# A change to a kernel

A Trainium2 kernel in Tile for eight cores. Each change is traced through the code before it is run; then its result is given, and at the end why.

## The inputs

From the reference program:

~~~python
kernel_name = 'mk_adaln_attn_ffn_d1_seqx_r4_7d7228'
~~~

The reference program's inputs, by name, type and shape, before any split over the cores:

~~~text
x: bfloat16 [4, 512, 256]
cond_512: bfloat16 [4, 128]
L0_cond_down_project: bfloat16 [256, 64]
L0_cond_down_gamma: bfloat16 [128, 64]
L0_cond_down_beta: bfloat16 [128, 64]
L0_cond_up_project: bfloat16 [64, 256]
L0_cond_up_gamma: bfloat16 [128, 256]
L0_cond_up_beta: bfloat16 [128, 256]
L0_attn_Wp: bfloat16 [256, 40]
L0_attn_bp: bfloat16 [40]
L0_attn_Wv: bfloat16 [256, 256]
L0_attn_Wo: bfloat16 [256, 256]
L0_cond2_W_dec: bfloat16 [128, 7710]
L0_cond2_b_dec: bfloat16 [7710]
L0_cond2_V: bfloat16 [30, 256]
L0_ffn_gate_w: bfloat16 [8, 256]
L0_ffn_expert_w: bfloat16 [8, 256, 256]
~~~

## The kernel

This version passes the check below.

~~~python
import numpy as np
import ml_dtypes
import concourse.bass as bass
import concourse.tile as tile
from concourse import mybir
from concourse.replica_groups import get_cc_xor_peer_info
BF = mybir.dt.bfloat16
F32 = mybir.dt.float32
U32 = mybir.dt.uint32
ACT = mybir.ActivationFunctionType
ALU = mybir.AluOpType
AX = mybir.AxisListType
NEG = -30000.0
ARMS = 128
def input_shard_spec():
    return {
        "x": (("core_a", "core_b"), None, None),
        "L0_ffn_expert_w": (("core_a", "core_b", "hbm"), None, None),
    }
def _features():
    a = np.zeros((128, 4, 128), np.float32)
    for g in range(4):
        for hh in range(2):
            h = 2 * g + hh
            f = 0
            for depth in range(1, 6):
                for node in range(1 << depth):
                    for j in range(depth):
                        bit = (node >> (depth - 1 - j)) & 1
                        row = h * 5 + j + (0 if bit else 40)
                        a[row, g, hh * 64 + f] = 1.0
                    f += 1
    return a.reshape(128, 512)
def _masks():
    i = np.arange(128)[:, None]
    j = np.arange(128)[None, :]
    out = np.zeros((128, 2, 2, 128), np.float32)
    for h in range(2):
        out[:, h, 0, :] = np.where(j <= i, 0.0, NEG)
        out[:, h, 1, :] = np.where((j <= i) if h else (j < i), 0.0, NEG)
    return out.reshape(128, 512)
def kernel(tc, ins, outs):
    nc = tc.nc
    bf = ml_dtypes.bfloat16
    x, cond = ins["x"], ins["cond_512"]
    out = outs[0]
    iota = np.arange(8, dtype=np.float32)[None, :].repeat(128, 0)
    spread_cols = np.zeros((128, 128), np.float32)
    for n in range(72):
        spread_cols[n if n < 32 else n - 16 if n < 64 else n - 32, n] = 1.0
    cst_np = np.concatenate([_features(), _masks(), iota, spread_cols], axis=1)
    idn_d = nc.inline_tensor(np.eye(128, dtype=np.float32).astype(bf), name="idn_d")
    cst_d = nc.inline_tensor(cst_np.astype(bf), name="cst_d")
    with (
        tc.sbuf_pool(name="w", bufs=1) as W,
        tc.sbuf_pool(name="pt", bufs=8) as PTP,
        tc.sbuf_pool(name="sm", bufs=4) as SM,
        tc.sbuf_pool(name="mx", bufs=16) as MX,
        tc.psum_pool(name="pa", bufs=3) as PA,
        tc.psum_pool(name="pb", bufs=2) as PB,
        tc.psum_pool(name="px", bufs=1) as PX,
        tc.psum_pool(name="pc", bufs=2) as PC,
    ):
        def pa(shape, dt=F32):
            return PA.tile(shape, dt, name="pa_t", tag="pa_t")
        def px(shape, dt=F32):
            return PX.tile(shape, dt, name="px_t", tag="px_t")
        def pb(shape, dt=F32):
            return PB.tile(shape, dt, name="pb_t", tag="pb_t")
        def pc(shape, dt=F32):
            return PC.tile(shape, dt, name="ctx", tag="ctx")
        with tc.manual_schedule():
            nc.scalar.preload_act_table_set("natural_log_exp_and_others")
            x_sb = W.tile([128, 2, 2, 256], BF, name="x_sb")
            xv = x[0].rearrange("(hf p par) d -> p hf par d", hf=2, par=2)
            ident_t = W.tile([128, 128], BF, name="ident_t")
            ident = ident_t[:]
            cT = W.tile([128, 4], BF, name="cT")
            gd = W.tile([128, 2, 64], BF, name="gd")
            dp = W.tile([128, 2, 64], BF, name="dp")
            wc = W.tile([128, 2, 336], BF, name="wc")
            gu = W.tile([128, 2, 256], BF, name="gu")
            up = W.tile([128, 256], BF, name="up")
            bpt = W.tile([80, 1], BF, name="bpt")
            feat = W.tile([80, 512], BF, name="feat")
            cst = W.tile([128, 648], BF, name="cst")
            wd = W.tile([128, 1088], BF, name="wd")
            we = W.tile([128, 2, 256], BF, name="we")
            vg = W.tile([128, 256], BF, name="vg")
            bd = W.tile([128, 188], BF, name="bd")
            wo = W.tile([128, 2, 256], BF, name="wo")
            V = nc.vector
            S = nc.scalar
            P = nc.gpsimd
            SP = nc.sync
            T = nc.tensor
            junk = W.tile([128, 512], BF, name="junk")
            def flat(k):
                return ins[k].rearrange("(t p) h -> p t h", p=128)
            V.memset(junk[:], 0.0)
            V.memset(vg[:], 0.0)
            V.memset(wd[:, 990:1088], 0.0)
            SP.dma_start(out=dp[:], in_=flat("L0_cond_down_project"))
            S.dma_start(out=cT[:], in_=cond.rearrange("b c -> c b"))
            SP.dma_start(out=x_sb[:, 0], in_=xv[:, 0])
            S.dma_start(out=ident, in_=idn_d[:, :])
            SP.dma_start(out=gu[:, 1, :], in_=ins["L0_cond_up_beta"][:, :])
            S.dma_start(out=up[0:64, :], in_=ins["L0_cond_up_project"][:, :])
            SP.dma_start(out=wc[:, :, 0:40], in_=flat("L0_attn_Wp"))
            SP.dma_start(out=x_sb[:, 1], in_=xv[:, 1])
            P.dma_start(out=gd[:, 0, :], in_=ins["L0_cond_down_gamma"][:, :])
            P.dma_start(out=gd[:, 1, :], in_=ins["L0_cond_down_beta"][:, :])
            P.dma_start(out=gu[:, 0, :], in_=ins["L0_cond_up_gamma"][:, :])
            bpv = ins["L0_attn_bp"].rearrange("(p o) -> p o", o=1)
            P.dma_start(out=bpt[0:40, :], in_=bpv)
            P.dma_start(out=bpt[40:80, :], in_=bpv)
            P.dma_start(out=vg[0:30, :], in_=ins["L0_cond2_V"][:, :])
            P.dma_start(out=vg[32:40, :], in_=ins["L0_ffn_gate_w"][:, :])
            P.dma_start(out=wd[:, 960:990], in_=ins["L0_cond2_W_dec"][:, 7680:7710])
            SP.dma_start(out=wc[:, :, 80:336], in_=flat("L0_attn_Wv"))
            SP.dma_start(out=feat[:], in_=cst_d[0:80, 0:512])
            SP.dma_start(out=we[:], in_=ins["L0_ffn_expert_w"][0].rearrange("(t p) h -> p t h", p=128))
            pid_a = S.partition_id()
            wdv = ins["L0_cond2_W_dec"][:, 0:7680].rearrange("m (j i k) -> m j i k", j=2, k=30)
            S.dma_start(out=wd[:, 0:960].rearrange("m (j i k) -> m j i k", j=2, k=30), in_=wdv[:, :, bass.ds(pid_a * 16, 16), :])
            SP.dma_start(out=cst[:], in_=cst_d[:, 512:1160])
            pid_s = SP.partition_id()
            bdv = ins["L0_cond2_b_dec"][0:7680].rearrange("(j i k) -> i j k", j=2, k=30)
            V.memset(bd[:], 0.0)
            SP.dma_start(out=bd[0:16, 0:60].rearrange("i (j k) -> i j k", j=2), in_=bdv[bass.ds(pid_s * 16, 16), :, :])
            P.dma_start(out=bd[0:1, 60:90], in_=ins["L0_cond2_b_dec"][7680:7710].rearrange("(o k) -> o k", o=1))
            SP.dma_start(out=wo[:], in_=flat("L0_attn_Wo"))
            iot = cst[:, 512:520]
            idp = cst[:, 520:648]
            pid_v = V.partition_id()
            bsel = V.snap(pid_v // 2)
            hsel = V.snap(pid_v % 2)
            wdb = W.tile([128, 2, 128], BF, name="wdb")
            V.memset(wdb[:, :, 64:128], 0.0)
            V.memset(up[64:128, :], 0.0)
            ones = W.tile([128, 128], BF, name="ones")
            V.memset(ones[:], 1.0)
            mk = W.tile([128, 512], BF, name="mk")
            V.memset(mk[:, 0:256], 0.0)
            sgn = W.tile([80, 1], F32, name="sgn")
            V.memset(sgn[:], -1.0)
            V.memset(sgn[0:40], 1.0)
            uul = W.tile([128, 40], BF, name="uul")
            V.memset(uul[:], 0.0)
            vgT = W.tile([128, 2, 128], BF, name="vgT")
            V.memset(vgT[:, :, 72:128], 0.0)
            isx = W.tile([128, 40], BF, name="isx")
            V.memset(isx[:], 0.0)
            va = W.tile([128, 4, 8, 33], BF, name="va")
            V.memset(va[:, :, :, 32:33], 1.0)
            uT = W.tile([128, 4, 160], BF, name="uT")
            V.memset(uT[:], 0.0)
            qz = W.tile([128, 2, 4, 2, 128], BF, name="qz")
            V.memset(qz[:, 1], 0.0)
            P.memset(qz[:, 0], 0.0)
            pid_g = P.partition_id()
            wrm = pc([128, 512])
            def warm(n, cols=512):
                for _ in range(n):
                    T.matmul(wrm[:, 0:cols], lhsT=junk[:, 0:128], rhs=junk[:, 0:cols], start=True, stop=True)
            xT = W.tile([128, 2, 4, 128], BF, name="xT")
            def transpose_x(hf, copies=(V.tensor_copy, S.copy)):
                for dt, pp in ((0, pa), (1, pb)):
                    p = pp([128, 2, 128], BF)
                    for t in range(2):
                        T.transpose(p[:, t], x_sb[:, hf, t, dt * 128 : dt * 128 + 128], ident)
                    copies[dt](xT[:, dt, 2 * hf : 2 * hf + 2], p[:])
            def xTs(dt, hf):
                return xT[:, dt, 2 * hf : 2 * hf + 2].rearrange("p t q -> p (t q)")
            act = W.tile([128, 4, 128], BF, name="act")
            actf = act[:].rearrange("p t q -> p (t q)")
            zv = W.tile([80, 2, 256], F32, name="zv")
            ze = W.tile([80, 2, 256], F32, name="ze")
            lp = W.tile([80, 2, 256], BF, name="lp")
            def down(hf):
                p = pa([128, 256])
                for dt in range(2):
                    T.matmul(p[:], lhsT=wdb[:, dt], rhs=xTs(dt, hf), start=dt == 0, stop=dt == 1)
                return p
            def path_x(hf):
                zp = pa([128, 256])
                for dt in range(2):
                    T.matmul(zp[0:80], lhsT=wc[:, dt, 0:80], rhs=xTs(dt, hf), start=dt == 0, stop=False)
                return zp
            def path_act(hf, zp):
                T.matmul(zp[0:80], lhsT=ww[:, 0:80], rhs=actf[:, hf * 256 : hf * 256 + 256], start=False, stop=True)
                V.tensor_scalar(zv[:, hf], zp[0:80], bias[:], -40.0, ALU.add, ALU.max)
            def exp_path(hf):
                S.activation(ze[:, hf], zv[:, hf], ACT.Exp, scale=-1.0)
            def log_path(hf):
                S.activation(lp[:, hf], ze[:, hf], ACT.Ln, bias=1.0)
            c_col = W.tile([128, 1], BF, name="c_col")
            wdn = W.tile([128, 2, 64], F32, name="wdn")
            ug = W.tile([128, 2], F32, name="ug")
            ub = W.tile([128, 2], BF, name="ub")
            upT = W.tile([128, 2, 128], BF, name="upT")
            wg = W.tile([128, 2, 336], BF, name="wg")
            bias = W.tile([80, 1], F32, name="bias")
            def up_weights(n0, n1):
                p = pb([128, n1 - n0])
                for dt in range(2):
                    T.matmul(p[:], lhsT=ub[:, dt : dt + 1].broadcast_to([128, 128]), rhs=wc[:, dt, n0:n1], start=dt == 0, stop=False)
                for dt in range(2):
                    T.matmul(p[:], lhsT=upT[:, dt], rhs=wg[:, dt, n0:n1], start=False, stop=dt == 1)
                V.tensor_copy(ww[:, n0:n1], p[:])
            ww = W.tile([128, 336], BF, name="ww")
            def values_x(hf, p, tt):
                for dt in range(2):
                    T.matmul(p[:, tt], lhsT=xT[:, dt, 2 * hf + tt], rhs=wc[:, dt, 80:336], start=tt + dt == 0, stop=False, skip_group_check=True)
            def values_act(hf, p, tt):
                T.matmul(p[:, tt], lhsT=act[:, 2 * hf + tt], rhs=ww[:, 80:336], start=False, stop=True, skip_group_check=True)
            def values_out(hf, p, copy):
                copy(va[:, 2 * hf : 2 * hf + 2, :, 0:32], p[:].rearrange("p t (h e) -> p t h e", h=8))
            fs = [W.tile([128, 4, 2, 128], BF, name=f"f{hf}") for hf in range(2)]
            def features(hf, gp, copies=True, pool=pa):
                p = pool([128, 2, 256])
                for gg in range(2):
                    g = 2 * gp + gg
                    T.matmul(p[:, gg], lhsT=feat[:, g * 128 : g * 128 + 128], rhs=lp[:, hf], start=True, stop=True)
                S.activation(fs[hf][:, 2 * gp : 2 * gp + 2].rearrange("p g t q -> p g (t q)"), p[:], ACT.Exp, scale=-1.0)
                if copies:
                    queries(hf, gp, P.tensor_copy, hsel_g)
            def queries(hf, gp, copy, sel):
                for hh in range(2):
                    r = hh * 64
                    copy(
                        qz[r : r + 62, hf, 2 * gp : 2 * gp + 2, hh], fs[hf][r : r + 62, 2 * gp : 2 * gp + 2, bass.ds(sel, 1), :].rearrange("p g o q -> p (g o) q")
                    )
            hsel_g = P.snap(pid_g % 2)
            weT = W.tile([128, 2, 2, 128], BF, name="weT")
            bb = W.tile([16, 2, 416], BF, name="bb")
            def gate_basis():
                p = px([128, 2, 72])
                for ht in range(2):
                    T.matmul(p[:, ht], lhsT=vg[:, ht * 128 : ht * 128 + 128], rhs=idp[:, 0:72], start=ht == 0, stop=True, skip_group_check=True)
                V.tensor_copy(vgT[:, :, 0:72], p[:])
            def gate_project():
                p = px([128, 8])
                for ht in range(2):
                    T.matmul(p[:], lhsT=vgT[:, ht], rhs=vgT[:, ht, 64:72], start=ht == 0, stop=ht == 1)
                S.copy(isx[0:30, 32:40], p[0:30])
            def expert_transpose():
                p = px([128, 2, 2, 128], BF)
                for ht in range(2):
                    for ft in range(2):
                        T.transpose(p[:, ht, ft], we[:, ft, ht * 128 : ht * 128 + 128], ident)
                V.tensor_copy(weT[:], p[:])
            def decode_u(p, i0, i1):
                for i in range(i0, min(i1, 32)):
                    T.matmul(p[:, i, :], lhsT=wd[:, 30 * i : 30 * i + 128], rhs=cT[:], start=i == 0, stop=False, skip_group_check=True)
                if i1 > 32:
                    T.matmul(p[:, 32, 0:1], lhsT=wd[:, 960:1088], rhs=c_col[:], start=False, stop=False, skip_group_check=True)
            def decode_bias(p):
                for jj in range(2):
                    T.matmul(
                        p[:, 16 * jj : 16 * jj + 16, :], lhsT=bd[:, 30 * jj : 30 * jj + 128], rhs=ident[:, 0:16].unsqueeze(2).broadcast_to([128, 16, 4]),
                        start=False, stop=False, skip_group_check=True,
                    )
                T.matmul(p[:, 32, :], lhsT=bd[:, 60:188], rhs=ident[:, 0:1].broadcast_to([128, 4]), start=False, stop=True, skip_group_check=True)
                V.tensor_copy(uT[:, :, 0:33], p[:].rearrange("k i b -> k b i"))
            def finish_u():
                p = px([128, 9, 40])
                for j in range(2):
                    for b in range(4):
                        T.matmul(p[:, 4 * j + b], lhsT=uT[:, b, 16 * j : 16 * j + 128], rhs=isx[:], start=j + b == 0, stop=True, skip_group_check=True)
                T.matmul(p[:, 8], lhsT=uT[:, 0, 32:160], rhs=isx[:], start=False, stop=True, skip_group_check=True)
                S.copy(bb[:, :, 0:160].rearrange("p j (b k) -> p j b k", b=4), p[0:16, 0:8].rearrange("p (j b) k -> p j b k", j=2))
                S.copy(uul[0:1, :], p[0:1, 8])
            def finish_g():
                p = pc([128, 256])
                for ht in range(2):
                    T.matmul(p[:], lhsT=vgT[:, ht], rhs=weT[:, ht].rearrange("p a b -> p (a b)"), start=ht == 0, stop=False)
                T.matmul(p[:], lhsT=idp, rhs=vg[:], start=False, stop=True)
                for j in range(2):
                    S.copy(bb[:, j, 160:416], p[32 * j : 32 * j + 16])
            warm(5)
            V.tensor_copy(c_col[:], cT[:, bass.ds(bsel, 1)])
            warm(2, 128)
            pg0 = pb([128, 64])
            T.matmul(pg0[:], lhsT=c_col[:].broadcast_to([128, 128]), rhs=gd[:, 0], start=True, stop=True)
            warm(1, 256)
            pg1 = px([128, 64])
            T.matmul(pg1[:], lhsT=c_col[:].broadcast_to([128, 128]), rhs=gd[:, 1], start=True, stop=True)
            V.tensor_tensor(wdn[:], dp[:], pg0[:].unsqueeze(1).broadcast_to([128, 2, 64]), ALU.mult)
            V.tensor_tensor(wdb[:, :, 0:64], wdn[:], pg1[:].unsqueeze(1).broadcast_to([128, 2, 64]), ALU.add)
            transpose_x(0)
            pq = px([128, 2, 2])
            for k in range(2):
                for dt in range(2):
                    T.matmul(pq[:, k, dt : dt + 1], lhsT=gu[:, k, dt * 128 : dt * 128 + 128], rhs=c_col[:], start=True, stop=True)
            V.tensor_copy(ug[:], pq[:, 0])
            V.tensor_copy(ub[:], pq[:, 1])
            V.tensor_scalar(wc[:, :, 40:80], wc[:, :, 0:40], -1.0, None, ALU.mult)
            for dt in range(2):
                V.tensor_scalar(wg[:, dt, 0:80], wc[:, dt, 0:80], ug[:, dt : dt + 1], None, ALU.mult)
            warm(1, 256)
            pu = pb([128, 2, 128], BF)
            for dt in range(2):
                T.transpose(pu[:, dt, :], up[:, dt * 128 : dt * 128 + 128], ident)
            S.copy(upT[:], pu[:])
            d0 = down(0)
            S.activation(actf[:, 0:256], d0[:], ACT.Relu)
            z0 = path_x(0)
            up_weights(0, 80)
            transpose_x(1, (S.copy, V.tensor_copy))
            V.tensor_tensor(bias[:], bpt[:], sgn[:], ALU.mult)
            for dt in range(2):
                P.tensor_scalar(wg[:, dt, 80:336], wc[:, dt, 80:336], ug[:, dt : dt + 1], 0.0, ALU.mult, ALU.add)
            xo = W.tile([128, 2, 256], BF, name="xo")
            P.tensor_copy(xo[:].unsqueeze(2), x_sb[:, :, bass.ds(hsel_g, 1), :])
            xTo = W.tile([128, 2, 2, 128], BF, name="xTo")
            for hf in range(2):
                P.tensor_copy(xTo[:, :, hf], xT[:, :, 2 * hf : 2 * hf + 2][:, :, bass.ds(hsel_g, 1)].rearrange("p d o q -> p (d o) q"))
            path_act(0, z0)
            d1 = down(1)
            S.activation(actf[:, 256:512], d1[:], ACT.Relu)
            z1 = path_x(1)
            v0 = pc([128, 2, 256])
            values_x(0, v0, 0)
            exp_path(0)
            log_path(0)
            path_act(1, z1)
            exp_path(1)
            up_weights(80, 336)
            expert_transpose()
            V.tensor_copy(mk[:, 256:512].unsqueeze(1), cst[:, 0:512].rearrange("p (h k) -> p h k", h=2)[:, bass.ds(hsel, 1)])
            V.tensor_copy(isx[0:30, 0:32], ident[0:30, 0:32])
            features(0, 0, False)
            log_path(1)
            features(0, 1, False)
            values_x(0, v0, 1)
            for tt in range(2):
                values_act(0, v0, tt)
            values_out(0, v0, S.copy)
            hsel_a = S.snap(pid_a % 2)
            bbr = W.tile([128, 2, 416], BF, name="bbr")
            recvs = [W.tile([128, 4, 2, 256], BF, name=f"recv{qt}") for qt in range(2)]
            with tc.collective(replica_groups=[list(range(8))], shared_outs=[bbr[:], recvs[0][:], recvs[1][:]], sems=3) as cc:
                st = {}
                ctxs = {}
                def ctx_tile(qt, half):
                    if (qt, half) not in ctxs:
                        ctxs[qt, half] = PC.tile([128, 8 if qt == 0 else 4, 33], F32, name="ctx", tag="ctx")
                        if qt == 0:
                            ctxs[0, 1] = ctxs[0, 0]
                    return ctxs[qt, half]
                def score(qt, g, by, heads=(0, 1)):
                    if qt == 0:
                        p = pa([128, 2, 256])
                        for hh in range(2):
                            T.matmul(p[:, hh], lhsT=qz[:, 0, g, hh], rhs=fs[0][:, g].rearrange("p t q -> p (t q)"), start=True, stop=True)
                        ss = {0: p[:, 0], 1: p[:, 1]}
                    else:
                        ss = {}
                        for hh in heads:
                            p = pa([128, 512])
                            for hf in range(2):
                                T.matmul(p[:, hf * 256 : hf * 256 + 256], lhsT=qz[:, 1, g, hh], rhs=fs[hf][:, g].rearrange("p t q -> p (t q)"), start=True, stop=True)
                            ss[hh] = p[:]
                    m0 = 256 if qt == 0 else 0
                    for hh in heads:
                        mx = MX.tile([128, 1], F32, name="mx")
                        jk = PTP.tile([128, 512], BF, name="jk")
                        V.tensor_tensor_reduce(out=jk[:, m0:512], in0=ss[hh], in1=mk[:, m0:512], scale=-0.2, scalar=1e30, op0=ALU.add, op1=ALU.min, accum_out=mx[:])
                        st["jk", qt, g, hh] = jk, mx
                    for hh in heads:
                        if by[hh] is not None:
                            shift(qt, g, hh, by[hh])
                def shift(qt, g, hh, by):
                    jk, mx = st["jk", qt, g, hh]
                    m0 = 256 if qt == 0 else 0
                    jm = st[qt, g, hh] = PTP.tile([128, 512], BF, name="jm")
                    by.tensor_scalar(jm[:, m0:512], jk[:, m0:512], -1.0, mx[:], ALU.mult, ALU.add)
                def probs(qt, g, hh=None):
                    tp = pb([128, 4, 128])
                    pt = PTP.tile([128, 4, 128], BF, name="pt")
                    hs = range(2) if hh is None else (hh,)
                    n = 4 // len(hs)
                    for i, h in enumerate(hs):
                        jm = st[qt, g, h]
                        for t in range(n):
                            k = 128 * (4 - n + t)
                            T.matmul(tp[:, i * n + t], lhsT=jm[:, k : k + 128], rhs=ident, start=i + t == 0, stop=True, skip_group_check=True)
                    S.activation(pt[:], tp[:], ACT.Exp)
                    for i, h in enumerate(hs):
                        st["pt", qt, g, h] = pt[:, i * n : i * n + n]
                def context(qt, g, hs=(0, 1)):
                    ctx = ctx_tile(qt, g // 2)
                    first = g == 0 or (qt == 1 and g == 2)
                    n = 2 + 2 * qt
                    for hh in hs:
                        pt = st.pop(("pt", qt, g, hh))
                        h = 2 * g + hh - (4 * (g // 2) if qt else 0)
                        for t in range(n):
                            T.matmul(
                                ctx[:, h], lhsT=pt[:, t], rhs=va[:, t, 2 * g + hh], start=first and hh + t == 0, stop=t == n - 1, skip_group_check=True
                            )
                VC, SC = V.tensor_copy, S.copy
                uu = W.tile([128, 2, 40], BF, name="uu")
                wou = W.tile([128, 2, 40], BF, name="wou")
                woT = W.tile([128, 2, 2, 128], BF, name="woT")
                def wo_transpose():
                    p = pc([128, 2, 2, 128], BF)
                    for dt in range(2):
                        for ct in range(2):
                            T.transpose(p[:, dt, ct], wo[:, ct, dt * 128 : dt * 128 + 128], ident)
                    S.copy(woT[:], p[:])
                def gather_u(pp):
                    p = pp([128, 2, 40])
                    for ct in range(2):
                        for dt in range(2):
                            T.matmul(p[:, ct], lhsT=woT[:, dt, ct], rhs=uu[:, dt], start=dt == 0, stop=dt == 1)
                    S.copy(wou[:], p[:])
                def normalize(qt, ct, steps="rm"):
                    ctx = ctx_tile(qt, ct)
                    n = 8 if qt == 0 else 4
                    if "r" in steps:
                        rec = st["rec", qt, ct] = SM.tile([128, n], F32, name="rec")
                        V.reciprocal(rec[:], ctx[:, :, 32])
                    if "m" in steps:
                        ctn = SM.tile([128, n, 32], BF, name="ctn")
                        V.tensor_tensor(ctn[:], ctx[:, :, 0:32], st["rec", qt, ct][:].unsqueeze(2).broadcast_to([128, n, 32]), ALU.mult)
                        for i in range(n // 4):
                            st["ctn", qt, ct + i] = ctn[:, 4 * i : 4 * i + 4]
                def turn(qt, cts, pp, copy):
                    p = pp([128, len(cts), 128], BF)
                    cxT = SM.tile([128, len(cts), 128], BF, name="cxT")
                    for i, ct in enumerate(cts):
                        T.transpose(p[:, i], st["ctn", qt, ct].rearrange("p h e -> p (h e)"), ident)
                        st["cxT", qt, ct] = cxT[:, i]
                    copy(cxT[:], p[:])
                def scores_x(qt, pp):
                    c0 = 32 * qt
                    zs = st["zs", qt] = pp([128, 40 - c0])
                    T.matmul(zs[:], lhsT=ones[:], rhs=uul[:, c0:40], start=True, stop=False)
                    for dt in range(2):
                        T.matmul(zs[:], lhsT=xTo[:, dt, qt], rhs=uu[:, dt, c0:40], start=False, stop=False)
                def scores_ctx(qt, ct):
                    T.matmul(st["zs", qt][:], lhsT=st["cxT", qt, ct], rhs=wou[:, ct, 32 * qt : 40], start=False, stop=ct == 1)
                reps = W.tile([128, 5, 2, 8, 16], BF, name="reps")
                def spread(i, a):
                    for j in range(2):
                        P.tensor_copy(reps[:, i, j], a[:, 16 * j : 16 * j + 16].unsqueeze(1).broadcast_to([128, 8, 16]))
                def rep(i, j):
                    return reps[:, i, j].rearrange("p e k -> p (e k)")
                def basis_x(qt, pp):
                    zr = st["zr", qt] = pp([128, 2, 128])
                    for j in range(2):
                        T.matmul(zr[:, j], lhsT=rep(4, j), rhs=ones[:], start=j == 0, stop=False, skip_group_check=True)
                        for dt in range(2):
                            T.matmul(zr[:, j], lhsT=rep(dt, j), rhs=xTo[:, dt, qt], start=False, stop=False, skip_group_check=True)
                def basis_ctx(qt, ct):
                    zr = st["zr", qt]
                    for j in range(2):
                        T.matmul(zr[:, j], lhsT=rep(2 + ct, j), rhs=st["cxT", qt, ct], start=False, stop=ct == 1, skip_group_check=True)
                    if ct == 1:
                        zrs = st["zrs", qt] = SM.tile([128, 2, 128], BF, name="zrs")
                        S.copy(zrs[:], zr[:])
                def out_x(qt, po):
                    st["po", qt] = po
                    for i, p in enumerate(po):
                        n = 256 // len(po)
                        T.matmul(p[:], lhsT=ident, rhs=xo[:, qt, i * n : i * n + n], start=True, stop=False)
                def out_ctx(qt, ct):
                    for i, p in enumerate(st["po", qt]):
                        n = 256 // len(st["po", qt])
                        T.matmul(p[:], lhsT=st["cxT", qt, ct], rhs=wo[:, ct, i * n : i * n + n], start=False, stop=False)
                def choose(qt, steps="tie"):
                    zs = st["zs", qt]
                    gate = zs[:, 32 - 32 * qt : 40 - 32 * qt]
                    if "t" in steps:
                        top = st["top", qt] = SM.tile([128, 8], F32, name="top")
                        V.max(top[:], gate)
                    if "i" in steps:
                        idx = st["idx", qt] = SM.tile([128, 8], U32, name="idx")
                        V.max_index(idx[:], st["top", qt][:], gate)
                    if "z" in steps:
                        zz = st["zz", qt] = SM.tile([128, 2, 8, 16], BF, name="zz")
                        V.tensor_tensor(
                            zz[:], st["eq"][:].unsqueeze(1).unsqueeze(3).broadcast_to([128, 2, 8, 16]),
                            zs[:, 0:32].rearrange("p (j k) -> p j k", j=2).unsqueeze(2).broadcast_to([128, 2, 8, 16]), ALU.mult,
                        )
                    if "e" in steps:
                        idx = st["idx", qt]
                        if qt == 0:
                            eq = st["eq"] = SM.tile([128, 8], BF, name="eq")
                            V.tensor_tensor(eq[:], iot, idx[:, 0:1].broadcast_to([128, 8]), ALU.is_equal)
                        else:
                            eq = st["zz", qt] = SM.tile([128, 8, 16], BF, name="eqw")
                            V.tensor_tensor(eq[:], iot.unsqueeze(2).broadcast_to([128, 8, 16]), idx[:, 0:1].unsqueeze(2).broadcast_to([128, 8, 16]), ALU.is_equal)
                def turn_zz(qt, pp):
                    n = 2 - qt
                    p = pp([128, n, 128], BF)
                    for j in range(n):
                        src = st["zz", qt][:, j] if qt == 0 else st["zz", qt][:]
                        T.transpose(p[:, j], src.rearrange("p e k -> p (e k)"), ident)
                    zzT = st["zzT", qt] = SM.tile([128, 2, 128], BF, name="zzT")
                    if qt == 0:
                        V.tensor_copy(zzT[:], p[:])
                    else:
                        V.tensor_tensor(zzT[:], st["zrs", qt][:], p[:].broadcast_to([128, 2, 128]), ALU.mult)
                def expert(qt):
                    zzT, po = st["zzT", qt], st["po", qt]
                    n = 256 // len(po)
                    for i, p in enumerate(po):
                        for j in range(2):
                            T.matmul(p[:], lhsT=zzT[:, j], rhs=bbr[:, j, 160 + i * n : 160 + i * n + n], start=False, stop=j == 1)
                        ((SC,) if qt == 0 else (VC, SC))[i](recvs[qt][:, 0, 0, i * n : i * n + n], p[:])
                ov = out.rearrange("b (q p par) d -> p b q par d", q=2, par=2)
                def send(qt):
                    recv = recvs[qt]
                    for arm in tc.SwitchCoreId([mybir.EngineType.Pool, mybir.EngineType.SP], n=ARMS):
                        r = arm.logical % 8
                        if r:
                            to = get_cc_xor_peer_info(arm.logical, r, node_id_4=arm.node_id_4)
                            mask, n, m = to.peer_dma_mask, 0, 0
                            for e in range(16):
                                if mask >> e & 1 and n < 8:
                                    m |= 1 << e
                                    n += 1
                            cc.remote_dma(
                                recv[:, r // 2, r % 2, :], recv[:, 0, 0, :], remote_sem=cc.sems[1 + qt],
                                pid=to.peer_pid, routing_id=to.peer_routing_id, dma_engine_mask=m,
                            )
                        else:
                            cc.wait_inc(cc.sems[1 + qt], 7 * 8, acquire=[recv[:]])
                            nc.sync.dma_start(out=ov[:, :, qt], in_=recv[:])
                VC, SC = V.tensor_copy, S.copy
                VV, PP, NN = (V, V), (P, P), (None, None)
                queries(0, 0, VC, hsel)
                gate_basis()
                pd = pc([128, 33, 4])
                decode_u(pd, 0, 9)
                score(0, 0, NN)
                features(1, 0, False, pb)
                gate_project()
                queries(0, 1, P.tensor_copy, hsel_g)
                shift(0, 0, 0, V)
                shift(0, 0, 1, V)
                score(0, 1, NN)
                features(1, 1, False, pb)
                queries(1, 0, P.tensor_copy, hsel_g)
                decode_u(pd, 9, 33)
                decode_bias(pd)
                queries(1, 1, SC, hsel_a)
                shift(0, 1, 0, P)
                shift(0, 1, 1, V)
                score(0, 2, PP)
                probs(0, 0)
                finish_u()
                score(0, 3, PP)
                score(1, 0, PP, (0,))
                probs(0, 1)
                score(1, 0, PP, (1,))
                finish_g()
                inc = cc.remote_dma_broadcast_einops(
                    bbr[:].rearrange("p j f -> p (j f)"), bb[:].rearrange("p j f -> p (j f)"), remote_sem=cc.sems[0], repeat="R p f -> S (R p) f"
                )
                probs(0, 2)
                score(1, 1, PP, (0,))
                wo_transpose()
                probs(0, 3)
                score(1, 1, PP, (1,))
                context(0, 0)
                score(1, 2, PP, (0,))
                probs(1, 0, 0)
                context(0, 1)
                cc.wait_inc(cc.sems[0], inc, acquire=[bbr[:]])
                V.tensor_copy(uu[:], bbr[:, :, bass.ds(bsel * 40, 40)])
                score(1, 2, PP, (1,))
                probs(1, 0, 1)
                context(0, 2)
                score(1, 3, NN, (0,))
                probs(1, 1, 0)
                gather_u(px)
                score(1, 3, NN, (1,))
                probs(1, 1, 1)
                context(0, 3)
                shift(1, 3, 0, V)
                normalize(0, 0, "r")
                shift(1, 3, 1, V)
                normalize(0, 0, "m")
                v1 = px([128, 2, 256])
                probs(1, 2, 0)
                values_x(1, v1, 0)
                values_act(1, v1, 0)
                probs(1, 2, 1)
                values_x(1, v1, 1)
                values_act(1, v1, 1)
                values_out(1, v1, VC)
                spread(4, uul)
                for dt in range(2):
                    spread(dt, uu[:, dt])
                for dt in range(2):
                    spread(2 + dt, wou[:, dt])
                probs(1, 3, 0)
                probs(1, 3, 1)
                turn(0, (0, 1), pa, VC)
                scores_x(0, px)
                context(1, 0)
                context(1, 1)
                scores_ctx(0, 0)
                scores_ctx(0, 1)
                normalize(1, 0, "r")
                choose(0, "t")
                normalize(1, 0, "m")
                choose(0, "i")
                context(1, 2)
                context(1, 3, (0,))
                context(1, 3, (1,))
                choose(0, "e")
                normalize(1, 1, "r")
                choose(0, "z")
                normalize(1, 1, "m")
                out_x(0, [pb([128, 256])])
                turn(1, (0,), pa, SC)
                basis_x(1, pa)
                turn_zz(0, px)
                turn(1, (1,), pb, SC)
                out_ctx(0, 0)
                out_ctx(0, 1)
                scores_x(1, pa)
                scores_ctx(1, 0)
                basis_ctx(1, 0)
                scores_ctx(1, 1)
                expert(0)
                send(0)
                choose(1)
                basis_ctx(1, 1)
                po1 = [pa([128, 128]), pc([128, 128])]
                out_x(1, po1)
                out_ctx(1, 0)
                turn_zz(1, px)
                out_ctx(1, 1)
                expert(1)
                send(1)
~~~

## The check

Each version is built for the chip and then run in the instruction-level simulator with its race detector on. The run must end, and the outputs must be finite and agree with the reference within bounds. A version can fail by a data race, a semaphore race, a deadlock, NaN or inf, wrong values, a read of memory that it has not written, or a refusal by the build. The simulator fills memory that was never written with NaN and refuses most reads of bytes that still belong to an earlier tile. Tile gives a tile its slot at its first write; tiles of one tag take their slots in the order in which the code first writes them, while other ready work may be reordered; a deadlock over slots is found when the kernel is built. The race detector takes semaphore waits and drains, with what follows from them, as order. Queue order serves between TensorE's matmuls and transposes, except in the row-tile case below; on another engine it does not order a compute instruction's write after an earlier compute instruction's read, whatever the distance. It also counts as data races, when nothing orders them, two engines on one PSUM bank and 32-partition quadrant, reads included; two matmuls from different row tiles of one tiling mode into one bank and quadrant; and two Pool instructions in which different Q7 cores both read or both write the same 16 partitions, the cores being counted from each operand's start partition. A wait on an engine's compute instruction covers its earlier compute instructions. Most reads of SBUF or PSUM bytes last written under another tensor's name are refused, padding included.

## Change 1, to the kernel above

~~~diff
--- before.py
+++ after.py
@@ -12,6 +12,7 @@
 AX = mybir.AxisListType
 NEG = -30000.0
 ARMS = 128
+EXP40 = float(np.exp(40.0))
 def input_shard_spec():
     return {
         "x": (("core_a", "core_b"), None, None),
@@ -104,13 +105,13 @@
             S.dma_start(out=cT[:], in_=cond.rearrange("b c -> c b"))
             SP.dma_start(out=x_sb[:, 0], in_=xv[:, 0])
             S.dma_start(out=ident, in_=idn_d[:, :])
-            SP.dma_start(out=gu[:, 1, :], in_=ins["L0_cond_up_beta"][:, :])
             S.dma_start(out=up[0:64, :], in_=ins["L0_cond_up_project"][:, :])
             SP.dma_start(out=wc[:, :, 0:40], in_=flat("L0_attn_Wp"))
             SP.dma_start(out=x_sb[:, 1], in_=xv[:, 1])
             P.dma_start(out=gd[:, 0, :], in_=ins["L0_cond_down_gamma"][:, :])
             P.dma_start(out=gd[:, 1, :], in_=ins["L0_cond_down_beta"][:, :])
             P.dma_start(out=gu[:, 0, :], in_=ins["L0_cond_up_gamma"][:, :])
+            P.dma_start(out=gu[:, 1, :], in_=ins["L0_cond_up_beta"][:, :])
             bpv = ins["L0_attn_bp"].rearrange("(p o) -> p o", o=1)
             P.dma_start(out=bpt[0:40, :], in_=bpv)
             P.dma_start(out=bpt[40:80, :], in_=bpv)
@@ -119,11 +120,11 @@
             P.dma_start(out=wd[:, 960:990], in_=ins["L0_cond2_W_dec"][:, 7680:7710])
             SP.dma_start(out=wc[:, :, 80:336], in_=flat("L0_attn_Wv"))
             SP.dma_start(out=feat[:], in_=cst_d[0:80, 0:512])
+            SP.dma_start(out=cst[:], in_=cst_d[:, 512:1160])
             SP.dma_start(out=we[:], in_=ins["L0_ffn_expert_w"][0].rearrange("(t p) h -> p t h", p=128))
             pid_a = S.partition_id()
             wdv = ins["L0_cond2_W_dec"][:, 0:7680].rearrange("m (j i k) -> m j i k", j=2, k=30)
             S.dma_start(out=wd[:, 0:960].rearrange("m (j i k) -> m j i k", j=2, k=30), in_=wdv[:, :, bass.ds(pid_a * 16, 16), :])
-            SP.dma_start(out=cst[:], in_=cst_d[:, 512:1160])
             pid_s = SP.partition_id()
             bdv = ins["L0_cond2_b_dec"][0:7680].rearrange("(j i k) -> i j k", j=2, k=30)
             V.memset(bd[:], 0.0)
@@ -143,8 +144,8 @@
             mk = W.tile([128, 512], BF, name="mk")
             V.memset(mk[:, 0:256], 0.0)
             sgn = W.tile([80, 1], F32, name="sgn")
-            V.memset(sgn[:], -1.0)
-            V.memset(sgn[0:40], 1.0)
+            V.memset(sgn[:], 1.0)
+            V.memset(sgn[0:40], -1.0)
             uul = W.tile([128, 40], BF, name="uul")
             V.memset(uul[:], 0.0)
             vgT = W.tile([128, 2, 128], BF, name="vgT")
@@ -189,9 +190,8 @@
                 return zp
             def path_act(hf, zp):
                 T.matmul(zp[0:80], lhsT=ww[:, 0:80], rhs=actf[:, hf * 256 : hf * 256 + 256], start=False, stop=True)
-                V.tensor_scalar(zv[:, hf], zp[0:80], bias[:], -40.0, ALU.add, ALU.max)
-            def exp_path(hf):
-                S.activation(ze[:, hf], zv[:, hf], ACT.Exp, scale=-1.0)
+                S.activation(zv[:, hf], zp[0:80], ACT.Exp, bias=bias[:], scale=-1.0)
+                V.tensor_scalar(ze[:, hf], zv[:, hf], EXP40, None, ALU.min)
             def log_path(hf):
                 S.activation(lp[:, hf], ze[:, hf], ACT.Ln, bias=1.0)
             c_col = W.tile([128, 1], BF, name="c_col")
@@ -225,12 +225,15 @@
                 S.activation(fs[hf][:, 2 * gp : 2 * gp + 2].rearrange("p g t q -> p g (t q)"), p[:], ACT.Exp, scale=-1.0)
                 if copies:
                     queries(hf, gp, P.tensor_copy, hsel_g)
-            def queries(hf, gp, copy, sel):
+            def features1(hf, g, pool):
+                p = pool([128, 256])
+                T.matmul(p[:], lhsT=feat[:, g * 128 : g * 128 + 128], rhs=lp[:, hf], start=True, stop=True)
+                S.activation(fs[hf][:, g].rearrange("p t q -> p (t q)"), p[:], ACT.Exp, scale=-1.0)
+            def queries(hf, gp, copy, sel, gs=(0, 2)):
                 for hh in range(2):
                     r = hh * 64
-                    copy(
-                        qz[r : r + 62, hf, 2 * gp : 2 * gp + 2, hh], fs[hf][r : r + 62, 2 * gp : 2 * gp + 2, bass.ds(sel, 1), :].rearrange("p g o q -> p (g o) q")
-                    )
+                    a, b = 2 * gp + gs[0], 2 * gp + gs[1]
+                    copy(qz[r : r + 62, hf, a:b, hh], fs[hf][r : r + 62, a:b, bass.ds(sel, 1), :].rearrange("p g o q -> p (g o) q"))
             hsel_g = P.snap(pid_g % 2)
             weT = W.tile([128, 2, 2, 128], BF, name="weT")
             bb = W.tile([16, 2, 416], BF, name="bb")
@@ -290,25 +293,26 @@
             V.tensor_tensor(wdb[:, :, 0:64], wdn[:], pg1[:].unsqueeze(1).broadcast_to([128, 2, 64]), ALU.add)
             transpose_x(0)
             pq = px([128, 2, 2])
-            for k in range(2):
-                for dt in range(2):
-                    T.matmul(pq[:, k, dt : dt + 1], lhsT=gu[:, k, dt * 128 : dt * 128 + 128], rhs=c_col[:], start=True, stop=True)
+            for dt in range(2):
+                T.matmul(pq[:, 0, dt : dt + 1], lhsT=gu[:, 0, dt * 128 : dt * 128 + 128], rhs=c_col[:], start=True, stop=True)
             V.tensor_copy(ug[:], pq[:, 0])
-            V.tensor_copy(ub[:], pq[:, 1])
             V.tensor_scalar(wc[:, :, 40:80], wc[:, :, 0:40], -1.0, None, ALU.mult)
             for dt in range(2):
                 V.tensor_scalar(wg[:, dt, 0:80], wc[:, dt, 0:80], ug[:, dt : dt + 1], None, ALU.mult)
-            warm(1, 256)
+            d0 = down(0)
+            S.activation(actf[:, 0:256], d0[:], ACT.Relu)
             pu = pb([128, 2, 128], BF)
             for dt in range(2):
                 T.transpose(pu[:, dt, :], up[:, dt * 128 : dt * 128 + 128], ident)
-            S.copy(upT[:], pu[:])
-            d0 = down(0)
-            S.activation(actf[:, 0:256], d0[:], ACT.Relu)
+            V.tensor_copy(upT[:], pu[:])
+            for dt in range(2):
+                T.matmul(pq[:, 1, dt : dt + 1], lhsT=gu[:, 1, dt * 128 : dt * 128 + 128], rhs=c_col[:], start=True, stop=True)
+            V.tensor_copy(ub[:], pq[:, 1])
             z0 = path_x(0)
             up_weights(0, 80)
+            V.tensor_tensor(bias[:], bpt[:], sgn[:], ALU.mult)
+            path_act(0, z0)
             transpose_x(1, (S.copy, V.tensor_copy))
-            V.tensor_tensor(bias[:], bpt[:], sgn[:], ALU.mult)
             for dt in range(2):
                 P.tensor_scalar(wg[:, dt, 80:336], wc[:, dt, 80:336], ug[:, dt : dt + 1], 0.0, ALU.mult, ALU.add)
             xo = W.tile([128, 2, 256], BF, name="xo")
@@ -316,23 +320,21 @@
             xTo = W.tile([128, 2, 2, 128], BF, name="xTo")
             for hf in range(2):
                 P.tensor_copy(xTo[:, :, hf], xT[:, :, 2 * hf : 2 * hf + 2][:, :, bass.ds(hsel_g, 1)].rearrange("p d o q -> p (d o) q"))
-            path_act(0, z0)
+            log_path(0)
             d1 = down(1)
             S.activation(actf[:, 256:512], d1[:], ACT.Relu)
             z1 = path_x(1)
             v0 = pc([128, 2, 256])
             values_x(0, v0, 0)
-            exp_path(0)
-            log_path(0)
             path_act(1, z1)
-            exp_path(1)
             up_weights(80, 336)
-            expert_transpose()
+            features1(0, 0, pa)
+            features1(0, 1, pb)
             V.tensor_copy(mk[:, 256:512].unsqueeze(1), cst[:, 0:512].rearrange("p (h k) -> p h k", h=2)[:, bass.ds(hsel, 1)])
             V.tensor_copy(isx[0:30, 0:32], ident[0:30, 0:32])
-            features(0, 0, False)
             log_path(1)
             features(0, 1, False)
+            expert_transpose()
             values_x(0, v0, 1)
             for tt in range(2):
                 values_act(0, v0, tt)
@@ -350,7 +352,13 @@
                             ctxs[0, 1] = ctxs[0, 0]
                     return ctxs[qt, half]
                 def score(qt, g, by, heads=(0, 1)):
-                    if qt == 0:
+                    if qt == 0 and g == 0:
+                        ss = {}
+                        for hh, pool in enumerate((pa, pb)):
+                            p = pool([128, 256])
+                            T.matmul(p[:], lhsT=qz[:, 0, 0, hh], rhs=fs[0][:, 0].rearrange("p t q -> p (t q)"), start=True, stop=True)
+                            ss[hh] = p[:]
+                    elif qt == 0:
                         p = pa([128, 2, 256])
                         for hh in range(2):
                             T.matmul(p[:, hh], lhsT=qz[:, 0, g, hh], rhs=fs[0][:, g].rearrange("p t q -> p (t q)"), start=True, stop=True)
@@ -532,7 +540,8 @@
                             nc.sync.dma_start(out=ov[:, :, qt], in_=recv[:])
                 VC, SC = V.tensor_copy, S.copy
                 VV, PP, NN = (V, V), (P, P), (None, None)
-                queries(0, 0, VC, hsel)
+                queries(0, 0, VC, hsel, (0, 1))
+                queries(0, 0, P.tensor_copy, hsel_g, (1, 2))
                 gate_basis()
                 pd = pc([128, 33, 4])
                 decode_u(pd, 0, 9)
~~~

### Trace

1. Hunks in order:
- A constant `EXP40`.
- The DMA of `gu[:, 1, :]` moves from SP to Pool; the `cst` load moves ahead of `we`.
- `sgn` has its signs exchanged.
- `path_act` becomes a ScalarE Exp from PSUM into `zv`, then a VectorE min into `ze`; `exp_path` goes.
- `features1` is added (one `g`, 256 columns); `queries` gains `gs`.
- The `pq` matmuls split into two pairs; `down(0)` moves up; one `warm` goes; `upT` is copied by VectorE; `bias` and `path_act(0)` come before `transpose_x(1)`.
- `log_path(0)` moves up; `features(0, 0)` becomes `features1` on tags `pa_t` and `pb_t`; `expert_transpose` moves down.
- `score(0, 0)` takes one `pa_t` and one `pb_t` tile.
- `queries(0, 0)` splits between VectorE and Pool.

2. Is the sign algebra preserved? Before, rows 0:40 held z + bp, rows 40:80 held −z − bp (`wc[:, :, 40:80]` is the negative), then exp(−·). Now `scale=-1.0` negates `zp` and `bias` is added after it. So the bias must be −bp on 0:40 and +bp on 40:80. `V.memset(sgn[:], 1.0)` then `V.memset(sgn[0:40], -1.0)` give exactly that. The values agree.

3. Does the clamp agree? exp(−max(v, −40)) equals min(exp(−v), e^40). The Ln still sees at most 1 + e^40, as before. An infinity could appear in `zv` only for v below about −88. The min turns it into 2.35e17, but an intermediate infinity might be flagged. The input scale is not printed, so nothing shown makes v that large. This stays a residual risk.

4. Are the new operands legal? The Exp reads `zp[0:80]` in PSUM, fp32, with a [80, 1] F32 SBUF bias and an fp32 SBUF output; the Trainium skill's ScalarE page allows a per-partition pointer bias. `V.tensor_scalar(..., EXP40, None, ALU.min)` has the same form as the `-1.0, None, ALU.mult` call. `V.tensor_copy(upT[:], pu[:])` reads bf16 from PSUM and writes SBUF, which is legal.

5. Who writes each new read first? `bias` is written by VectorE just before `path_act(0, z0)` and needs `bpt` and `sgn`, both issued earlier. `ww[:, 0:80]` is copied in `up_weights(0, 80)` before it. That reads `ub`, `upT` and `wg[:, :, 0:80]`, all written above. `d0` reads `wdb` and `xT` for half 0, written by then. `gu[:, 1]` comes by Pool DMA and its reader waits on it.

6. `pq` is one bank. TensorE writes `pq[:, 0]`, VectorE reads it into `ug`, and TensorE later writes `pq[:, 1]` in that bank. Can the read and the write meet? Both are accesses to one tile by two engines, and same-bank pairs of two engines within one tile are serialized by generated semaphores. `start=True` clears bits, not data, and no sum is open there. A loop of waits would need `ug` to depend on the later pair; it depends only on the first. VectorE's next PSUM copy, `upT`, waits on transposes that stand before the second pair on TensorE, so the two queues advance.

7. Slots of `pb_t`, two in number: pg0→0, transpose_x(0)→1, pu→0, up_weights(0,80)→1, transpose_x(1)→0, up_weights(80,336)→1, features1(0,1)→0, score(0,0) hh=1→1, features(1,0)→0, features(1,1)→1. Does any need a reader that stands behind it? features1(0,1) needs transpose_x(1)'s VectorE copy, earlier. The score tile needs up_weights(80,336)'s copy, earlier. features(1,1) needs `V.tensor_tensor_reduce` of score(0,0), written earlier and waiting only on earlier TensorE work. No cycle.

8. Slots of `pa_t`, three: transpose_x(0)→0, d0→1, z0→2, transpose_x(1)→0, d1→1, z1→2, features1(0,0)→0, features(0,1)→1, score(0,0) hh=0→2, score(0,1)→0. z1 needs z0 read by the Exp of `path_act(0)`, now earlier still. The score tile needs z1 read by `path_act(1)`. Each release precedes its taker. `px_t`: pq, then expert_transpose, then gate_basis; the last pq reader is the `ub` copy. `ctx` keeps wrm, v0, then pd on wrm's slot, with the last warm earlier than before.

9. Do ScalarE and VectorE wait in a ring around `path_act`? ScalarE order: Exp(0), copy of xT, Ln(0), Relu(1), Exp(1), two feature Exps, Ln(1). VectorE's min(0) waits on Exp(0), and Ln(0) waits on min(0). VectorE's xT copy stands after min(0). The min(1) waits on Exp(1), which needs only z1 from TensorE. The chain runs forward.

10. Coverage of `fs[0]`: features1 gives g=0 and g=1, features(0,1) gives g=2 and g=3. lhsT is `feat` [80,128], rhs `lp` [80,256], output 1 KiB, in one bank. `queries` with (0,1) gives `qz[..., 0:1, hh]`, with (1,2) gives 1:2; `queries(0, 1)` defaults to 2:4. All four groups are copied once, shapes [62,1,128] on both sides.

11. `qz[:, 0]` is zeroed by Pool, then VectorE writes g=0: a cross-engine write pair, ordered by a generated wait. The Pool copies start at partitions 0 and 64 on both operands, so each 16-partition group is served by one core per pair of instructions. No core conflict arises.

12. score(0,0): `ss[hh]` is [128,256] against `mk[:, 256:512]`, in two separate tiles, so no bank is shared. `mk` is written earlier and `cst` now arrives sooner. `jk` and `mx` are handled as before. `weT` is still copied before `finish_g`, and the later order has no earlier reader.

13. Weighing: no certain fault is found. The riskiest new access is the write of `pq[:, 1]` beside the read of `pq[:, 0]` in one bank, closed by the serialization of same-bank accesses between `V.tensor_copy(ug[:], pq[:, 0])` and the later matmuls. The unclamped Exp is the other doubt. The forecast is a pass.

Verdict before the run: it passes the check (chance of passing: 86 in 100).

### Result

The version produced NaN or inf.

~~~text
concourse.bass_interp.WorkerFailure: Worker process crashed during simulation: 1 (exit code 1), 2 (exit code 1), 3 (exit code 1), 4 (exit code 1), 5 (exit code 1), 6 (exit code 1), 7 (exit code 1), 8 (exit code 1)
Worker 1 raised bass_rust.NonfiniteError: dt.float32@pa_t_256_set:[[256, 80], [1, 256]]_acted has 10086 nonfinite elements, 49.248046875%
(The other workers' errors are in this exception's `raised`, and on stderr.)
~~~

## Trying a fix

Step 3 left this open as a risk. Worker 1's message names a [80, 256] fp32 result computed from a `pa_t` tile: the changed Exp in `path_act`. Of its 80 · 256 = 20480 elements 10086, or 49.25%, are nonfinite. Rows 40:80 are the negatives of rows 0:40, so at most one of each pair, 10240 in all, can lie below about −88, where exp(−v) exceeds fp32. Nearly every pair does. `ALU.min` with `EXP40` comes after the infinity has been written to `zv`. The clamp at −40 has to precede Exp. VectorE can add the bias and clamp while reading PSUM, as before; then `sgn` needs its former signs, because `scale=-1.0` again negates the biased value. Both halves use `path_act`, so one edit mends both.

~~~diff
--- before.py
+++ after.py
@@ -13,5 +13,4 @@
 NEG = -30000.0
 ARMS = 128
-EXP40 = float(np.exp(40.0))
 def input_shard_spec():
     return {
@@ -145,6 +144,6 @@
             V.memset(mk[:, 0:256], 0.0)
             sgn = W.tile([80, 1], F32, name="sgn")
-            V.memset(sgn[:], 1.0)
-            V.memset(sgn[0:40], -1.0)
+            V.memset(sgn[:], -1.0)
+            V.memset(sgn[0:40], 1.0)
             uul = W.tile([128, 40], BF, name="uul")
             V.memset(uul[:], 0.0)
@@ -191,6 +190,6 @@
             def path_act(hf, zp):
                 T.matmul(zp[0:80], lhsT=ww[:, 0:80], rhs=actf[:, hf * 256 : hf * 256 + 256], start=False, stop=True)
-                S.activation(zv[:, hf], zp[0:80], ACT.Exp, bias=bias[:], scale=-1.0)
-                V.tensor_scalar(ze[:, hf], zv[:, hf], EXP40, None, ALU.min)
+                V.tensor_scalar(zv[:, hf], zp[0:80], bias[:], -40.0, ALU.add, ALU.max)
+                S.activation(ze[:, hf], zv[:, hf], ACT.Exp, scale=-1.0)
             def log_path(hf):
                 S.activation(lp[:, hf], ze[:, hf], ACT.Ln, bias=1.0)
~~~

Exp now sees at least −40 and gives at most e^40, about 2.35e17, which fp32 and the Ln take as in the passing kernel. The bias signs agree with the addition again. The clamp needs only TensorE's z tile and earlier VectorE work; Exp then waits on it, so no ring arises. No tile or slot is added. The remaining doubt is a fault in the reordered head or split queries that the early stop hid. Chance of passing: 90 in 100.

The patched version passed the check.

The run confirms that bounding the argument before Exp passes with the rest of the change in place; the patched version was not run on a chip. It cures the fault, and gives up the Exp straight from PSUM with its fused bias; the moved loads, split matmuls and split features stay. No hunk was tested alone. The feature Exps do not need it: `feat` is 0 or 1 and `lp` nonnegative, so they stay at most 1.

## Why change 1 failed

The rule comes from the message: the simulator rejects a nonfinite result of an activation, even one that a later instruction clamps. Before the change, `V.tensor_scalar(zv[:, hf], zp[0:80], bias[:], -40.0, ALU.add, ALU.max)` protected the Exp by bounding its argument.

The change's arithmetic stands: min(+Inf, e^40) is e^40, the same value. The Trainium skill's page on ScalarE activation tables sends out-of-range inputs to a saturation cubic. If its value for Exp is at least e^40, the min gives the same result on a chip, and only the checker objects.

The trace in hindsight. Step 3 met the place and let it go: "an intermediate infinity might be flagged" and "nothing shown makes v that large". It took the unprinted input scale as a reason to expect small logits. The passing code's clamp at −40 was evidence that large negative logits were expected, and the change took that bound off the argument. Step 13 then named the `pq` bank as riskiest, although the same-tile serialization closes it, and put the unclamped Exp second. The recounts of slots, signs and coverage in steps 2, 7, 8 and 10 hold; only the shape [62,1,128] in step 10 is that of the split copies alone, since `queries(0, 1)` copies [62,2,128] on both sides. Step 11 is incomplete: it compares the Pool copies only with each other, while `P.memset(qz[:, 0], 0.0)` counts its cores from partition 0 and so writes partitions 64 and up with other cores than the copy that starts at 64; the patched version keeps these lines and passes, so this was not the fault.

To carry over. When a clamp on an Exp argument becomes a min on the Exp result, the two agree in value, but a check that rejects inf on the way sees the unclamped Exp; treat the removed clamp as a sign that its range is reached.
